# A change to a kernel

A Trainium2 kernel in Tile. Each change is traced through the code before it is run; then its result is given, and at the end why.

## The reference

~~~python
import numpy as np
import jax
import jax.numpy as jnp
def _softmax(x, axis=-1):
    return jax.nn.softmax(x, axis=axis)
def _gelu(x):
    return jax.nn.gelu(x, approximate=True)
def _silu(x):
    return jax.nn.silu(x)
def _sigmoid(x):
    return jax.nn.sigmoid(x)
def _layernorm(x, axis=-1, eps=1e-05):
    m = jnp.mean(x, axis=axis, keepdims=True)
    v = jnp.var(x, axis=axis, keepdims=True)
    return (x - m) / jnp.sqrt(v + eps)
def _scatter_add(tgt, idx, src, axis=0):
    return tgt.at[idx].add(src)
def _segment_sum(src, seg, n):
    return jax.ops.segment_sum(src, seg, n)
kernel_name = 'mk_seq_preln_d1_jaxref_r4_332231'
def setup_inputs(seed: int=0):
    np.random.seed(seed)
    _w = jnp.asarray
    def _L0_attn_setup():
        import jax, jax.numpy as jnp
        import numpy as np
        B, S, QD = (2, 1024, 512)
        H, D = (32, 64)
        INNER = H * D
        key = jax.random.key(seed)
        ks = jax.random.split(key, 6)
        scale = 1.0 / np.sqrt(QD)
        return {'hidden_states': jax.random.normal(ks[0], (B, S, QD), dtype=jnp.float32), 'Wq': jax.random.normal(ks[1], (QD, INNER), dtype=jnp.float32) * scale, 'Wk': jax.random.normal(ks[2], (QD, INNER), dtype=jnp.float32) * scale, 'Wv': jax.random.normal(ks[3], (QD, INNER), dtype=jnp.float32) * scale, 'Wo': jax.random.normal(ks[4], (INNER, QD), dtype=jnp.float32) * (1.0 / np.sqrt(INNER)), 'bo': jax.random.normal(ks[5], (QD,), dtype=jnp.float32) * 0.01}
    _L0_attn_in = _L0_attn_setup()
    def _L0_ffn_setup():
        import jax, jax.numpy as jnp
        import numpy as np
        E, TOP_K, D, H = (8, 2, 512, 352)
        B, S = (2, 512)
        key = jax.random.key(seed)
        ks = jax.random.split(key, 8)
        x = jax.random.normal(ks[0], (B, S, D), dtype=jnp.float32)
        gate_w = jax.random.normal(ks[1], (E, D), dtype=jnp.float32) * (1.0 / np.sqrt(D))
        gate_b = jax.random.normal(ks[2], (E,), dtype=jnp.float32) * 0.01
        bias = jnp.zeros((E,), dtype=jnp.float32)
        w1 = jax.random.normal(ks[3], (E, H, D), dtype=jnp.float32) * (1.0 / np.sqrt(D))
        b1 = jax.random.normal(ks[4], (E, H), dtype=jnp.float32) * 0.01
        w2 = jax.random.normal(ks[5], (E, D, H), dtype=jnp.float32) * (1.0 / np.sqrt(H))
        b2 = jax.random.normal(ks[6], (E, D), dtype=jnp.float32) * 0.01
        return {'x': x, 'gate_w': gate_w, 'gate_b': gate_b, 'bias': bias, 'w1': w1, 'b1': b1, 'w2': w2, 'b2': b2}
    _L0_ffn_in = _L0_ffn_setup()
    _d = {'L0_attn_hidden_states': _L0_attn_in['hidden_states'], 'L0_attn_Wq': _L0_attn_in['Wq'], 'L0_attn_Wk': _L0_attn_in['Wk'], 'L0_attn_Wv': _L0_attn_in['Wv'], 'L0_attn_Wo': _L0_attn_in['Wo'], 'L0_attn_bo': _L0_attn_in['bo'], 'L0_ffn_gate_w': _L0_ffn_in['gate_w'], 'L0_ffn_gate_b': _L0_ffn_in['gate_b'], 'L0_ffn_bias': _L0_ffn_in['bias'], 'L0_ffn_w1': _L0_ffn_in['w1'], 'L0_ffn_b1': _L0_ffn_in['b1'], 'L0_ffn_w2': _L0_ffn_in['w2'], 'L0_ffn_b2': _L0_ffn_in['b2']}
    _x0 = _d['L0_attn_hidden_states']
    _d['L0_attn_hidden_states'] = jax.random.normal(jax.random.fold_in(jax.random.key(seed), 1), (1, 2048, 512), dtype=_x0.dtype)
    del _x0
    return _d
def reference(L0_attn_hidden_states, L0_attn_Wq, L0_attn_Wk, L0_attn_Wv, L0_attn_Wo, L0_attn_bo, L0_ffn_gate_w, L0_ffn_gate_b, L0_ffn_bias, L0_ffn_w1, L0_ffn_b1, L0_ffn_w2, L0_ffn_b2):
    def _L0_attn_ref(hidden_states, Wq, Wk, Wv, Wo, bo):
        import jax, jax.numpy as jnp
        import numpy as np
        B, S, QD = (2, 1024, 512)
        H, D = (32, 64)
        INNER = H * D
        b, s, _ = hidden_states.shape
        def proj(W):
            return (hidden_states @ W).reshape(b, s, H, D).transpose(0, 2, 1, 3)
        q = jax.nn.relu(proj(Wq))
        k = jax.nn.relu(proj(Wk))
        v = proj(Wv)
        kv = jnp.einsum('bhsd,bhse->bhde', k, v)
        qkv = jnp.einsum('bhsd,bhde->bhse', q, kv)
        key_sum = k.sum(axis=2)
        normalizer = jnp.einsum('bhsd,bhd->bhs', q, key_sum)
        normalizer = jnp.clip(normalizer, 1e-06, None)[..., None]
        out = qkv / normalizer
        out = out.transpose(0, 2, 1, 3).reshape(b, s, INNER)
        return out @ Wo + bo
    def _L0_ffn_ref(x, gate_w, gate_b, bias, w1, b1, w2, b2):
        import jax, jax.numpy as jnp
        import numpy as np
        E, TOP_K, D, H = (8, 2, 512, 352)
        B, S = (2, 512)
        b, s, d = x.shape
        xf = x.reshape(-1, d)
        scores = xf @ gate_w.T + gate_b + bias
        top_scores, top_idx = jax.lax.top_k(scores, TOP_K)
        gates = jax.nn.softmax(top_scores, axis=-1)
        comb = jnp.sum(jax.nn.one_hot(top_idx, E, dtype=gates.dtype) * gates[..., None], axis=1)
        h = jax.nn.silu(jnp.einsum('td,ehd->teh', xf, w1) + b1)
        y = jnp.einsum('teh,edh->ted', h, w2) + b2
        out = jnp.einsum('ted,te->td', y, comb)
        return out.reshape(b, s, d)
    x = L0_attn_hidden_states
    x = x + _L0_attn_ref(_layernorm(x, axis=-1), L0_attn_Wq, L0_attn_Wk, L0_attn_Wv, L0_attn_Wo, L0_attn_bo)
    x = x + _L0_ffn_ref(_layernorm(x, axis=-1), L0_ffn_gate_w, L0_ffn_gate_b, L0_ffn_bias, L0_ffn_w1, L0_ffn_b1, L0_ffn_w2, L0_ffn_b2)
    return x
_drawn_inputs = setup_inputs
def setup_inputs(seed=0):
    import zlib
    import numpy as np
    out = dict(_drawn_inputs(seed))
    spreads = {'L0_ffn_bias': (0.0, 0.1)}
    factors = {'L0_ffn_b1': 8.0, 'L0_ffn_b2': 8.0}
    for name, (base, spread) in spreads.items():
        noise = np.random.default_rng([zlib.crc32(name.encode()), seed]).standard_normal(out[name].shape)
        drawn = base * np.exp(spread * noise) if base else spread * noise
        out[name] = jnp.asarray(drawn.astype(out[name].dtype))
    for name, factor in factors.items():
        out[name] = (out[name] * factor).astype(out[name].dtype)
    return out
~~~

## The kernel

This version passes the check below.

~~~python
from contextlib import ExitStack
import concourse.bass as bass
import concourse.tile as tile
from concourse import mybir
from concourse.bass import ds, ts
from concourse.masks import make_identity
from concourse._compat import with_exitstack
FP = mybir.dt.float32
FR = mybir.dt.float32r
BF = mybir.dt.bfloat16
I32 = mybir.dt.int32
U32 = mybir.dt.uint32
AF = mybir.ActivationFunctionType
ALU = mybir.AluOpType
AX = mybir.AxisListType
PSUM = bass.MemoryType.PSUM
DRAM = bass.MemoryType.DRAM
P = 128
N_TRASH = P
@with_exitstack
def linear_attention__then__moe_kernel(
    ctx: ExitStack,
    tc: tile.TileContext,
    x: bass.AP,
    wq: bass.AP,
    wk: bass.AP,
    wv: bass.AP,
    wo: bass.AP,
    bo: bass.AP,
    gate_w: bass.AP,
    gate_b: bass.AP,
    bias: bass.AP,
    w1: bass.AP,
    b1: bass.AP,
    w2: bass.AP,
    b2: bass.AP,
    out: bass.AP,
):
    nc = tc.nc
    S, C = x.shape
    INNER = wq.shape[1]
    E, HF = b1.shape
    D = 64
    CC = C // P
    NT = S // P
    TB = 512
    TT = TB // P
    NB = S // TB
    QW = 512
    NQ = INNER // QW
    PP = QW // P
    HQ = QW // D
    NH = -(-HF // P)
    HL = HF - (NH - 1) * P
    NTT = 2 * NT + E - 1
    J = NT
    EPS = 1e-5
    F1B = 3
    G1 = 8
    F1 = -(-(2 * G1 * P - E * (P - 1)) // P) // 2 * 2
    assert E * J == P
    const = ctx.enter_context(tc.tile_pool(name="const", bufs=1))
    fp1 = ctx.enter_context(tc.tile_pool(name="fp1", bufs=1))
    dram = ctx.enter_context(tc.tile_pool(name="dram", bufs=1, space=DRAM))
    ps = ctx.enter_context(tc.tile_pool(name="ps", bufs=2, space=PSUM))
    KB = 256
    W1N = E * CC * HF
    W2N = E * NH * C
    AREA = 2 * W1N + W2N
    area = const.tile([P, AREA], FR, name="area")
    def region(kb, n):
        return area[:, kb * KB : kb * KB + n]
    xT = [
        region(k0, 16 * KB).rearrange("p (l c s) -> p l c s", l=2, c=CC) for k0 in (0, 16, 32, 88)
    ]
    slot_s = [
        region(k0, 16 * KB).rearrange("p (c l n) -> p c l n", c=CC, l=2) for k0 in (48, 104)
    ]
    slot_n = [
        region(k0, 16 * KB).rearrange("p (c l n) -> p c l n", c=CC, l=2) for k0 in (64, 120)
    ]
    kvt = region(80, 4 * KB).rearrange("p (l a b) -> p l a b", l=2, a=PP)
    stage = region(84, 4 * KB).rearrange("p (l n) -> p l n", l=2)
    wos = [region(k0, 4 * KB).rearrange("p (l n) -> p l n", l=2) for k0 in (80, 84)]
    w1a = [
        area[:, l * W1N : (l + 1) * W1N].rearrange("p (e c h) -> p e c h", e=E, c=CC)
        for l in range(2)
    ]
    w1f = [area[:, l * W1N : (l + 1) * W1N] for l in range(2)]
    w2h = area[:, 2 * W1N :].rearrange("p (e k n) -> p e k n", e=E, k=NH)
    xnd = dram.tile([NT, P, 2, C], FR, name="xnd")
    kvd = dram.tile([NQ, P, 2, PP, P], FR, name="kvd")
    x1d = dram.tile([NT, P, C], FP, name="x1d")
    w1d = dram.tile([2, P, W1N], FR, name="w1d")
    xg_d = dram.tile([S, C + E], FP, name="xg_d")
    xg_1 = dram.tile([G1 * P, C + E], FP, name="xg_1")
    hd = dram.tile([F1, P, HF], FP, name="hd")
    def acc_bank(name):
        return ps.tile([P, 512], FP, tag="acc", bufs=4, name=name)
    def mm_bank(name):
        return ps.tile([P, 512], FP, tag="mm", bufs=2, name=name)
    def aux_bank(name):
        return ps.tile([P, 512], FP, tag="aux", bufs=2, name=name)
    def mm3(o, lhs, rhs, start, stop):
        (lh, ll), (rh, rl) = lhs, rhs
        nc.tensor.matmul(o, lh, rh, start=start, stop=False)
        nc.tensor.matmul(o, lh, rl, start=False, stop=False)
        nc.tensor.matmul(o, ll, rh, start=False, stop=stop)
    def split(hi, lo, src):
        nc.scalar.copy(hi, src)
        nc.vector.tensor_sub(lo, src, hi.bitcast(FP))
    def words(engine, o, i):
        engine.dma_start(o.bitcast(FP), i.bitcast(FP))
    ident = const.tile([P, P], FP, name="ident")
    make_identity(nc, ident)
    eps = const.tile([P, 1], FP, name="eps")
    nc.vector.memset(eps, EPS)
    nc.scalar.activation(const.tile([P, 1], FP, tag="sd", bufs=2, name="sd"), eps, AF.Sqrt)
    rc = ctx.enter_context(tc.tile_pool(name="rc", bufs=1))
    frp = ctx.enter_context(tc.tile_pool(name="frp", bufs=1))
    attn = ExitStack()
    fpb = attn.enter_context(tc.tile_pool(name="fpb", bufs=1))
    frw = attn.enter_context(tc.tile_pool(name="frw", bufs=1))
    xs = {}
    def load_x(t):
        xs[t] = fpb.tile([P, C], FP, tag="x", bufs=3, name="xt")
        nc.sync.dma_start(xs[t], x[ts(t, P), :])
    raws = {}
    def raw_load(key, src):
        raws[key] = fpb.tile([P, 512], FP, tag="raw", bufs=4, name="raw")
        nc.sync.dma_start(raws[key], src)
    def raw_split(key, hi, lo):
        split(hi, lo, raws.pop(key))
    load_x(0)
    for c in range(CC):
        raw_load(("k", 0, c), wk[ts(c, P), ts(0, QW)])
    load_x(1)
    def norm(xt, dst, on_act=False):
        st = const.tile([P, 6], FP, tag="st", bufs=2, name="st")
        nc.vector.bn_stats(st, xt)
        mv = const.tile([P, 2], FP, tag="mv", bufs=2, name="mv")
        nc.vector.bn_aggr(mv, st)
        sd = const.tile([P, 1], FP, tag="sd", bufs=2, name="sd")
        nc.scalar.activation(sd, mv[:, 1:2], AF.Sqrt, bias=eps)
        rs = const.tile([P, 1], FP, tag="rs", bufs=2, name="rs")
        nc.vector.reciprocal(rs, sd)
        if on_act:
            mr = const.tile([P, 1], FP, tag="mr", bufs=2, name="mr")
            nc.vector.tensor_scalar(mr, mv[:, 0:1], rs, -1.0, ALU.mult, ALU.mult)
            nc.scalar.activation(dst, xt, AF.Identity, bias=mr, scale=rs)
        else:
            nc.vector.tensor_scalar(dst, xt, mv[:, 0:1], rs, ALU.subtract, ALU.mult)
    def transpose4(src, name):
        tp = aux_bank(name)
        tp3 = tp.rearrange("p (c s) -> p c s", c=4)
        for c in range(4):
            nc.tensor.transpose(tp3[:, c, :], src[:, ts(c, P)], ident)
        return tp3
    xns, gacc, kts, kacc = {}, {}, {}, {}
    def a_norm(t):
        xn = fpb.tile([P, C], FP, tag="xn", bufs=3, name="xn")
        norm(xs.pop(t), xn)
        xns[t] = frw.tile([P, 2, C], FR, tag="xs", bufs=3, name="xn_hl")
        split(xns[t][:, 0, :], xns[t][:, 1, :], xn)
        words(nc.sync, xnd[t], xns[t])
        tp3 = transpose4(xn, "xtp")
        b, tt = divmod(t, TT)
        split(xT[b][:, 0, :, ts(tt, P)], xT[b][:, 1, :, ts(tt, P)], tp3)
    def a_xn(s):
        xns[s] = frw.tile([P, 2, C], FR, tag="xs", bufs=3, name="xn_hl")
        words(nc.sync, xns[s], xnd[s % NT])
    def xt_parts(t, c):
        b, tt = divmod(t, TT)
        return xT[b][:, 0, c, ts(tt, P)], xT[b][:, 1, c, ts(tt, P)]
    def parts(slot, c):
        return slot[:, c, 0, :], slot[:, c, 1, :]
    def a_k(s):
        j, t = divmod(s, NT)
        pk = mm_bank("pk")
        for c in range(CC):
            mm3(pk, xt_parts(t, c), parts(slot_s[j % 2], c), c == 0, c == CC - 1)
        k = frp.tile([P, 2, QW], FR, tag="kk", bufs=2, name="k")
        nc.scalar.activation(k[:, 0, :], pk, AF.Relu)
        nc.vector.scalar_tensor_tensor(
            k[:, 1, :], pk, 0.0, k[:, 0, :].bitcast(FP), ALU.max, ALU.subtract
        )
        kts[s] = k
        if t == 0:
            kacc[j] = fpb.tile([P, QW], FP, tag="kacc", bufs=2, name="kacc")
            nc.vector.tensor_scalar_max(kacc[j], pk, 0.0)
        else:
            nc.vector.scalar_tensor_tensor(kacc[j], pk, 0.0, kacc[j], ALU.max, ALU.add)
    def a_g(s):
        j, t = divmod(s, NT)
        if t == 0:
            gacc[j] = [acc_bank(f"g{c}") for c in range(CC)]
        k, xn = kts.pop(s), xns.pop(s)
        for c in range(CC):
            mm3(
                gacc[j][c], (xn[:, 0, ts(c, P)], xn[:, 1, ts(c, P)]), (k[:, 0, :], k[:, 1, :]),
                t == 0, t == NT - 1,
            )
        if t == NT - 1:
            for c in range(CC):
                split(slot_n[1][:, c, 0, :], slot_n[1][:, c, 1, :], gacc[j][c])
    ksb = {}
    def a_kv(j):
        pkv = aux_bank("pkv").rearrange("p (a b) -> p a b", a=PP)
        for p in range(PP):
            for c in range(CC):
                w, g = slot_n[0][:, c], slot_n[1][:, c]
                mm3(
                    pkv[:, p, :], (w[:, 0, ts(p, P)], w[:, 1, ts(p, P)]),
                    (g[:, 0, ts(p, P)], g[:, 1, ts(p, P)]), c == 0, c == CC - 1,
                )
        for r in range(0, P, D):
            o = slice(r, r + D)
            split(kvt[o, 0, :, o], kvt[o, 1, :, o], pkv[o, :, o])
        words(nc.sync, kvd[j], kvt)
        pks = aux_bank("pks")
        nc.tensor.matmul(pks, ones, kacc[j], start=True, stop=True)
        ksb[j] = fpb.tile([P, QW], FP, tag="ksb", bufs=NQ, name="ksb")
        nc.scalar.copy(ksb[j], pks)
    qs, qTs, x1s, xn2s, x2Ts, ms = {}, {}, {}, {}, {}, {}
    def b_x1(s):
        j, t = divmod(s, NT)
        x1s[s] = fpb.tile([P, C], FP, tag="x1", bufs=4, name="x1")
        if j == 0:
            nc.sync.dma_start(x1s[s], x[ts(t, P), :])
            nc.gpsimd.tensor_add(x1s[s], x1s[s], bo_b)
        else:
            nc.sync.dma_start(x1s[s], x1d[t])
    def b_q(s):
        j, t = divmod(s, NT)
        pq = mm_bank("pq")
        for c in range(CC):
            mm3(pq, xt_parts(t, c), parts(slot_s[j % 2], c), c == 0, c == CC - 1)
        q = fpb.tile([P, QW], FP, tag="x", bufs=3, name="q")
        nc.scalar.activation(q, pq, AF.Relu)
        qs[s] = q
    def b_n(s):
        j, t = divmod(s, NT)
        q = qs[s]
        q3 = q.rearrange("p (h d) -> p h d", h=HQ)
        qk = fpb.tile([P, QW], FP, tag="kacc", bufs=2, name="qk")
        (nc.gpsimd if j == NQ - 1 else nc.vector).tensor_mul(qk, q, ksb[j])
        n = rc.tile([P, HQ, 1], FP, tag="n", bufs=2, name="n")
        nc.vector.tensor_reduce(n, qk.rearrange("p (h d) -> p h d", h=HQ), AX.X, ALU.add)
        nc.vector.tensor_scalar_max(n, n, 1e-6)
        nc.vector.reciprocal(n, n)
        qn = fpb.tile([P, QW], FP, tag="xn", bufs=3, name="qn")
        nc.vector.tensor_tensor(
            qn.rearrange("p (h d) -> p h d", h=HQ), q3, n.to_broadcast([P, HQ, D]), ALU.mult
        )
        qs[s] = qn
    def b_t(s):
        tp3 = transpose4(qs.pop(s), "qtp")
        qT = frw.tile([P, 2, PP, P], FR, tag="xs", bufs=3, name="qT")
        split(qT[:, 0], qT[:, 1], tp3)
        qTs[s] = qT
    def b_m(j, p):
        if p == 0:
            ms[j] = frp.tile([P, 2, PP, P], FR, tag="kk", bufs=2, name="kv_sb")
            words(nc.sync, ms[j], kvd[j])
        kv, w = ms[j], wos[p % 2]
        raw_split(("o", j, p), w[:, 0, :], w[:, 1, :])
        pm = aux_bank("pm")
        mm3(pm, (kv[:, 0, p, :], kv[:, 1, p, :]), (w[:, 0, :], w[:, 1, :]), True, True)
        m = slot_n[j % 2][:, p]
        split(m[:, 0, :], m[:, 1, :], pm)
    def b_o(s):
        j, t = divmod(s, NT)
        po = acc_bank("po")
        qT = qTs.pop(s)
        for p in range(PP):
            mm3(po, (qT[:, 0, p, :], qT[:, 1, p, :]), parts(slot_n[j % 2], p), p == 0, p == PP - 1)
        x1 = x1s[s]
        nc.vector.tensor_add(x1, x1, po)
        if j < NQ - 1:
            nc.sync.dma_start(x1d[t], x1s.pop(s))
        else:
            nc.sync.dma_start(out[ts(t, P), :], x1)
            xn2 = fp1.tile([P, C], FP, tag="f1", bufs=F1B, name="xn2")
            norm(x1s.pop(s), xn2, on_act=True)
            nc.sync.dma_start(xg_d[ts(t, P), 0:C], xn2)
            if t < G1:
                nc.sync.dma_start(xg_1[ts(t, P), 0:C], xn2)
            xn2s[t] = xn2
    def b_t2(t):
        tp3 = transpose4(xn2s.pop(t), "x2tp")
        x2T = frp.tile([P, CC, P], FP, tag="kk", bufs=2, name="x2T")
        nc.scalar.copy(x2T, tp3)
        x2Ts[t] = x2T
    route, mks = {}, {}
    def b_s(t):
        x2T = x2Ts.pop(t)
        pg = acc_bank("pg")
        for c in range(CC):
            nc.tensor.matmul(pg[:, 0:E], x2T[:, c, :], gw[:, c, :], start=c == 0, stop=c == CC - 1)
        sc = rc.tile([P, E], FP, tag="sc", bufs=2, name="sc")
        nc.vector.tensor_add(sc, pg[:, 0:E], gsum)
        top = rc.tile([P, 8], FP, tag="top", bufs=2, name="top")
        nc.vector.max(top, sc)
        at = rc.tile([P, 8], U32, tag="at", bufs=2, name="at")
        nc.vector.max_index(at, top, sc)
        ef = rc.tile([P, 2, 1], FP, tag="ef", bufs=3, name="ef")
        nc.vector.tensor_copy(ef[:, :, 0], at[:, 0:2])
        mk = rc.tile([P, 2, E], BF, tag="mk", bufs=TT + 2, name="mk")
        nc.vector.tensor_tensor(
            mk, iota8.to_broadcast([P, 2, E]), ef.to_broadcast([P, 2, E]), ALU.is_equal
        )
        nc.vector.tensor_sub(dif[:, t : t + 1], top[:, 0:1], top[:, 1:2])
        m = rc.tile([P, E], BF, tag="m", bufs=2, name="m")
        nc.vector.tensor_add(m, mk[:, 0, :], mk[:, 1, :])
        route[t], mks[t] = (ef, m), mk
    def b_r(t):
        ef, m = route[t]
        mk = mks[t]
        pr = acc_bank("pr")
        nc.tensor.matmul(pr[:, 0:E], upper, m, start=True, stop=False)
        nc.tensor.matmul(pr[:, 0:E], ones_bf, macc, start=False, stop=True)
        nc.vector.tensor_add(macc, macc, m)
        mr = rc.tile([P, 2, E], FP, tag="mr", bufs=2, name="mr")
        nc.vector.tensor_tensor(
            mr, mk, pr[:, 0:E].rearrange("p (a e) -> p a e", a=1).to_broadcast([P, 2, E]), ALU.mult
        )
        rk = rc.tile([P, 2, 1], FP, tag="rk", bufs=2, name="rk")
        nc.vector.tensor_reduce(rk, mr, AX.X, ALU.add)
        jf = rc.tile([P, 2, 1], FP, tag="jf", bufs=2, name="jf")
        nc.vector.tensor_scalar(jf, rk, 1.0 / P, -(P - 1) / (2.0 * P), ALU.mult, ALU.add)
        nc.vector.tensor_scalar(jf, jf, 12582912.0, 12582912.0, ALU.add, ALU.subtract)
        pos = rc.tile([P, 2, 1], FP, tag="pos", bufs=2, name="pos")
        nc.vector.scalar_tensor_tensor(pos, jf, -float(P), rk, ALU.mult, ALU.add)
        ej = rc.tile([P, 2, 1], FP, tag="ej", bufs=2, name="ej")
        nc.vector.scalar_tensor_tensor(ej, ef, float(J), jf, ALU.mult, ALU.add)
        oh = frp.tile([P, 2, 2, P], FR, tag="hT", bufs=2, name="oh")
        for n in range(2):
            nc.gpsimd.tensor_scalar(oh[:, n, 0, :], iota, ej[:, n, :], None, ALU.is_equal)
            nc.gpsimd.tensor_scalar(
                oh[:, n, 1, :], iota, pos[:, n, :], tok1[:, t : t + 1], ALU.is_equal, ALU.mult
            )
        route[t] = oh
    tabs = {}
    ptab = {}
    def b_tab(t):
        g, first, last = (0, 0, G1 - 1) if t < G1 else (1, G1, NT - 1)
        if t == first:
            ptab[g] = acc_bank("ptab")
        oh = route.pop(t)
        for n in range(2):
            nc.tensor.matmul(
                ptab[g][:, 0:P], oh[:, n, 0, :], oh[:, n, 1, :],
                start=(t == first and n == 0), stop=(t == last and n == 1),
            )
        if t == last:
            tabs[g] = rc.tile([P, P], FR, name=f"tab{g}")
            nc.scalar.copy(tabs[g], ptab.pop(g)[:, 0:P])
    def b_gates(b):
        g = rc.tile([P, 2, TT], FP, tag="g", bufs=2, name="g")
        for n in range(2):
            nc.scalar.activation(g[:, n, :], dif[:, ts(b, TT)], AF.Sigmoid, scale=1.0 - 2.0 * n)
        for tt in range(TT):
            t = b * TT + tt
            mk = mks[t]
            cb = rc.tile([P, E], FP, tag="cb", bufs=2, name="cb")
            nc.vector.tensor_scalar(cb, mk[:, 0, :], g[:, 0, tt : tt + 1], None, ALU.mult)
            nc.vector.scalar_tensor_tensor(
                cb, mk[:, 1, :], g[:, 1, tt : tt + 1], cb, ALU.mult, ALU.add
            )
            nc.sync.dma_start(xg_d[ts(t, P), C : C + E], cb)
            if t < G1:
                nc.sync.dma_start(xg_1[ts(t, P), C : C + E], cb)
    ones = fpb.tile([P, P], FP, name="ones")
    nc.gpsimd.memset(ones, 1.0)
    ones_bf = rc.tile([P, P], BF, name="ones_bf")
    nc.gpsimd.memset(ones_bf, 1.0)
    upper = rc.tile([P, P], BF, name="upper")
    nc.gpsimd.affine_select(
        out=upper, in_=ones_bf, compare_op=ALU.is_gt, fill=0.0, base=0, pattern=[[1, P]],
        channel_multiplier=-1,
    )
    def temp():
        return fp1.tile([P, C + E], FP, tag="f1", bufs=F1B, name="temp")
    def iota_fp(name, shape, pattern, base, mult, dt=FP):
        ti = temp()[:, 0 : shape[1]].bitcast(I32)
        nc.gpsimd.iota(ti, pattern=pattern, base=base, channel_multiplier=mult)
        tf = rc.tile(shape, dt, name=name)
        nc.gpsimd.tensor_copy(tf, ti)
        return tf
    iota = iota_fp("iota", [P, P], [[1, P]], 0, 0, BF)
    iota8 = iota[:, 0:E].rearrange("p (a e) -> p a e", a=1)
    tok1 = iota_fp("tok1", [P, NT], [[P, NT]], 1, 1)
    part = iota_fp("part", [P, 1], [[0, 1]], 0, 1)
    e_of = rc.tile([P, 1], FP, name="e_of")
    nc.vector.tensor_scalar(e_of, part, 1.0 / J, -(J - 1) / (2.0 * J), ALU.mult, ALU.add)
    nc.vector.tensor_scalar(e_of, e_of, 12582912.0, 12582912.0, ALU.add, ALU.subtract)
    j_of = rc.tile([P, 1], FP, name="j_of")
    nc.vector.scalar_tensor_tensor(j_of, e_of, -float(J), part, ALU.mult, ALU.add)
    j128 = rc.tile([P, 1], FP, name="j128")
    nc.vector.tensor_scalar_mul(j128, j_of, float(P))
    j128f = rc.tile([P, 1], FP, name="j128f")
    nc.vector.tensor_scalar_add(j128f, j128, float(P - 1))
    trow = rc.tile([P, 1], FP, name="trow")
    nc.vector.tensor_scalar_add(trow, part, float(S + 1))
    j01 = const.tile([P, 2], FP, name="j01")
    for n in range(2):
        nc.vector.tensor_scalar(j01[:, n : n + 1], j_of, float(n), None, ALU.is_equal)
    e_bf = rc.tile([P, 1], BF, name="e_bf")
    nc.vector.tensor_copy(e_bf, e_of)
    same = rc.tile([P, E], FP, name="same")
    nc.vector.tensor_scalar(same, iota[:, 0:E], e_of, None, ALU.is_equal)
    pick = rc.tile([P, E, J], BF, name="pick")
    nc.vector.memset(pick, 0.0)
    nc.vector.tensor_copy(
        pick[:, :, 0:2], same.rearrange("p (e a) -> p e a", a=1).to_broadcast([P, E, 2])
    )
    macc = rc.tile([P, E], BF, name="macc")
    nc.vector.memset(macc, 0.0)
    dif = rc.tile([P, NT], FP, name="dif")
    gb = temp()[:, 0 : 2 * E].rearrange("p (l e) -> p l e", l=2)
    nc.gpsimd.dma_start(gb[:, 0, :], gate_b.partition_broadcast(P))
    nc.gpsimd.dma_start(gb[:, 1, :], bias.partition_broadcast(P))
    gsum = const.tile([P, E], FP, name="gsum")
    nc.gpsimd.tensor_add(gsum, gb[:, 0, :], gb[:, 1, :])
    gw = rc.tile([P, CC, E], FP, name="gw")
    nc.gpsimd.dma_start(gw, gate_w.rearrange("(c p) e -> p c e", p=P))
    bo_b = fpb.tile([P, C], FP, name="bo_b")
    nc.gpsimd.dma_start(bo_b, bo.partition_broadcast(P))
    b1m = const.tile([P, HF], FR, name="b1m")
    b1r = temp()[:, 0:HF]
    for e in range(E):
        nc.gpsimd.dma_start(b1r[e * J : (e + 1) * J, :], b1[e].partition_broadcast(J))
    b1h = temp()[:, 0:HF]
    nc.gpsimd.tensor_copy(b1m, b1r)
    nc.gpsimd.tensor_copy(b1h, b1m.bitcast(FP))
    nc.gpsimd.tensor_sub(b1r, b1r, b1h)
    nc.gpsimd.tensor_scalar(b1h, b1h, j01[:, 0:1], None, ALU.mult)
    nc.gpsimd.tensor_scalar(b1r, b1r, j01[:, 1:2], None, ALU.mult)
    nc.gpsimd.tensor_add(b1m, b1h, b1r)
    nc.gpsimd.memset(area[:, 80 * KB : 84 * KB].bitcast(FP), 0.0)
    trash = temp()[:, 0:C]
    nc.gpsimd.memset(trash, 0.0)
    nc.gpsimd.dma_start(out[S : S + N_TRASH, :], trash)
    for c in range(CC):
        raw_split(("k", 0, c), slot_s[0][:, c, 0, :], slot_s[0][:, c, 1, :])
    a_norm(0)
    n_w1 = W1N // 512
    for s in range(NQ * NT):
        j, t = divmod(s, NT)
        if j == 0:
            if t + 2 < NT:
                load_x(t + 2)
            if t + 1 < NT:
                a_norm(t + 1)
        if s + 1 >= NT and s + 1 < NQ * NT:
            a_xn(s + 1)
        if t == 8 and j + 1 < NQ:
            for c in range(CC):
                raw_load(("k", j + 1, c), wk[ts(c, P), ts(j + 1, QW)])
        if t in (9, 10, 11, 12) and j + 1 < NQ:
            c = t - 9
            w = slot_s[(j + 1) % 2]
            raw_split(("k", j + 1, c), w[:, c, 0, :], w[:, c, 1, :])
        if t == 9 and j == NQ - 1:
            for c in range(CC):
                raw_load(("q", 0, c), wq[ts(c, P), ts(0, QW)])
        if t in (10, 11, 12, 13) and j == NQ - 1:
            c = t - 10
            raw_split(("q", 0, c), slot_s[0][:, c, 0, :], slot_s[0][:, c, 1, :])
        if t == 12:
            for c in range(CC):
                raw_load(("v", j, c), wv[ts(c, P), ts(j, QW)])
        if t in (13, 14):
            for c in (2 * t - 26, 2 * t - 25):
                raw_split(("v", j, c), slot_n[0][:, c, 0, :], slot_n[0][:, c, 1, :])
        w = s - NT
        if 0 <= w < n_w1:
            if w == 0:
                raw_load(("w1", 0), w1[:, ts(0, 512)])
            raw_split(("w1", w), stage[:, 0, :], stage[:, 1, :])
            for l in range(2):
                words(nc.sync, w1d[l][:, ts(w, 512)], stage[:, l, :])
            if w + 1 < n_w1:
                raw_load(("w1", w + 1), w1[:, ts(w + 1, 512)])
        a_k(s)
        if s:
            a_g(s - 1)
        if j and t == 2:
            a_kv(j - 1)
    b_x1(0)
    b_x1(1)
    a_g(NQ * NT - 1)
    def load_o(j, p):
        raw_load(("o", j, p), wo[j * QW + p * P : j * QW + (p + 1) * P, :])
    def load_w1(l, e):
        n = CC * HF
        words(nc.gpsimd, w1f[l][:, e * n : (e + 1) * n], w1d[l][:, e * n : (e + 1) * n])
    def tail(s):
        t2 = s - (NQ - 1) * NT
        for lag, f in ((3, b_t2), (4, b_s), (5, b_r), (6, b_tab)):
            if 0 <= t2 - lag < NT:
                f(t2 - lag)
                if f is b_s and (t2 - lag) % TT == TT - 1:
                    b_gates((t2 - lag) // TT)
    NI = NTT + NTT % 2
    idx = const.tile([P, 2, NI], I32, name="idx")
    eid = const.tile([1, NI], I32, name="eid")
    sel2 = const.tile([P, NI, 1], FR, name="sel2")
    emask = const.tile([P, NI, E], BF, name="emask")
    taken = rc.tile([P, 1], FP, name="taken")
    def assign(g):
        i0, i1 = ((0, F1), (F1, NI))[g]
        n = i1 - i0
        wide = rc.tile([P, E, J], BF, tag="wide", bufs=1, name="wide")
        nc.vector.tensor_copy(
            wide, macc.rearrange("p (e a) -> p e a", a=1).to_broadcast([P, E, J])
        )
        pn = acc_bank("pn")
        nc.tensor.matmul(
            pn[:, 0:1], wide.rearrange("p e j -> p (e j)"), ones_bf[:, 0:1], start=True, stop=True
        )
        used = rc.tile([P, 1], FP, tag="used", bufs=2, name="used")
        if g == 0:
            nc.vector.tensor_tensor(used, pn[:, 0:1], j128f, ALU.is_gt)
        else:
            nc.vector.tensor_tensor(used, pn[:, 0:1], j128, ALU.is_gt)
            nc.vector.tensor_sub(used, used, taken)
        pi = acc_bank("pi")
        used_bf = rc.tile([P, 1], BF, tag="used_bf", bufs=2, name="used_bf")
        nc.vector.tensor_copy(used_bf, used)
        nc.tensor.matmul(pi[:, 0:1], upper, used_bf, start=True, stop=True)
        nth = rc.tile([P, 1], FP, tag="nth", bufs=2, name="nth")
        nc.vector.tensor_copy(nth, pi[:, 0:1])
        sel = rc.tile([P, NI], FR, tag="sel", bufs=1, name="sel")[:, 0:n]
        nc.vector.tensor_scalar(sel, iota[:, 0:n], nth, used, ALU.is_equal, ALU.mult)
        sel_bf = rc.tile([P, NI], BF, tag="sel_bf", bufs=1, name="sel_bf")[:, 0:n]
        nc.vector.tensor_scalar(sel_bf, iota[:, 0:n], nth, used, ALU.is_equal, ALU.mult)
        if g == 0:
            nc.vector.tensor_scalar(taken, nth, float(F1), used, ALU.is_lt, ALU.mult)
        pt = acc_bank("pt")
        for k in range(g + 1):
            nc.tensor.matmul(pt[:, 0:n], tabs[k], sel, start=k == 0, stop=k == g)
        nc.vector.tensor_scalar(idx[:, 0, i0:i1], pt[:, 0:n], 1.0, 0.0, ALU.subtract, ALU.max)
        pad = rc.tile([P, NI], FP, tag="pad", bufs=1, name="pad")[:, 0:n]
        nc.vector.tensor_scalar(pad, pt[:, 0:n], 0.0, trow, ALU.is_equal, ALU.mult)
        nc.vector.scalar_tensor_tensor(
            idx[:, 1, i0:i1], pt[:, 0:n], -1.0, pad, ALU.add, ALU.add
        )
        pe = acc_bank("pe")
        nc.tensor.matmul(pe[0:1, 0:n], e_bf, sel_bf, start=True, stop=True)
        nc.vector.tensor_copy(eid[:, i0:i1], pe[0:1, 0:n])
        po2 = mm_bank("po2")
        nc.tensor.matmul(
            po2[:, 0:n], pick.rearrange("p e j -> p (e j)"), sel_bf, start=True, stop=True
        )
        nc.scalar.copy(sel2[:, i0:i1, 0], po2[:, 0:n])
        sele = rc.tile([P, NI, E], BF, tag="sele", bufs=1, name="sele")[:, 0:n]
        nc.vector.tensor_tensor(
            sele, sel_bf.rearrange("p (i a) -> p i a", a=1).to_broadcast([P, n, E]),
            same.rearrange("p (a e) -> p a e", a=1).to_broadcast([P, n, E]), ALU.mult,
        )
        pm = mm_bank("pm")
        nc.tensor.matmul(
            pm[:, 0 : n * E], ones_bf, sele.rearrange("p i e -> p (i e)"), start=True, stop=True
        )
        nc.scalar.copy(emask[:, i0:i1].rearrange("p i e -> p (i e)"), pm[:, 0 : n * E])
    NS = NQ * NT
    for s in range(NS + 2):
        j, t = divmod(s, NT)
        if s + 2 < NS:
            b_x1(s + 2)
        if s < NS:
            b_q(s)
            b_n(s)
        if s == 0:
            for p in range(PP):
                load_o(0, p)
        if s == 1:
            a_kv(NQ - 1)
            for p in range(PP):
                b_m(0, p)
        if 2 <= s < NS + 2:
            b_o(s - 2)
        if 1 <= s < NS + 1:
            b_t(s - 1)
        if j < NQ - 1:
            if t == 4:
                for c in range(CC):
                    raw_load(("q", j + 1, c), wq[ts(c, P), ts(j + 1, QW)])
            if t in (5, 6, 7, 8):
                c = t - 5
                w = slot_s[(j + 1) % 2]
                raw_split(("q", j + 1, c), w[:, c, 0, :], w[:, c, 1, :])
            if t == 9:
                for p in range(PP):
                    load_o(j + 1, p)
            if t in (10, 11, 12, 13):
                b_m(j + 1, t - 10)
        tail(s)
        if s == (NQ - 1) * NT + G1 - 1 + 6:
            assign(0)
        for l, e, t0 in (
            (0, 0, 5), (0, 1, 5), (1, 1, 6), (1, 2, 6), (1, 3, 7), (1, 4, 7), (1, 5, 8), (1, 6, 8),
            (1, 7, 9), (0, 2, 9), (0, 3, 10), (0, 4, 10), (0, 5, 13), (0, 6, 13), (0, 7, 14), (1, 0, 14),
        ):
            if s == (NQ - 1) * NT + t0:
                load_w1(l, e)
    attn.close()
    cw = ctx.enter_context(tc.tile_pool(name="cw", bufs=1, reuse_waits="tile"))
    w2l = cw.tile([P, E, NH, C], FR, name="w2l")
    raw2 = {}
    def load_w2(e, k):
        n = P if k < NH - 1 else HL
        raw2[e, k] = cw.tile([P, C], FP, tag="y", bufs=2, name="raw2")
        nc.sync.dma_start(raw2[e, k][:n, :], w2[e, k * P : k * P + n, :])
        if k == NH - 1:
            nc.sync.dma_start(raw2[e, k][n : n + 1, :], b2[e : e + 1, :])
    def split_w2(e, k):
        n = P if k < NH - 1 else HL + 1
        split(w2h[:n, e, k, :], w2l[:n, e, k, :], raw2.pop((e, k))[:n, :])
    pieces = [(e, k) for e in range(E) for k in range(NH)]
    def prep_w2(n):
        for i in range(n):
            if pieces:
                load_w2(*pieces[0])
                split_w2(*pieces.pop(0))
    HB = 2
    hbuf = cw.tile([P, HB, NH * P], FP, name="hbuf")
    nc.vector.memset(hbuf[:, :, HF:], 0.0)
    nc.vector.memset(hbuf[:, :, HF : HF + 1], 1.0)
    gates = const.tile([P, NI], FP, name="gates")
    xgs, xgTs, hTs, hslot = {}, {}, {}, {}
    n_h = 0
    def c_e(i):
        return ds(
            nc.values_load(
                eid[0:1, i : i + 1], engines=[mybir.EngineType.PE], min_val=0, max_val=E - 1,
                skip_runtime_bounds_check_because="it is the number of one of the E experts, or 0",
            ),
            1,
        )
    def c_x(i):
        xg = fp1.tile([P, C + E], FP, tag="f1", bufs=F1B, name="xg")
        rows = xg_1 if i < F1 else xg_d
        nc.gpsimd.indirect_dma_start(
            xg, None, rows[:, :], bass.IndirectOffsetOnAxis(idx[:, 0, i : i + 1].bitcast(U32), 0)
        )
        xgs[i] = xg
    def c_t(i):
        xg = xgs.pop(i)
        tp3 = transpose4(xg, "xgtp")
        xgT = frp.tile([P, 2, CC, P], FR, tag="kk", bufs=2, name="xgT")
        split(xgT[:, 0], xgT[:, 1], tp3)
        xgTs[i] = xgT
        ge = const.tile([P, E], FP, tag="ge", bufs=2, name="ge")
        nc.vector.tensor_mul(ge, xg[:, C : C + E], emask[:, i, :])
        nc.vector.tensor_reduce(gates[:, i : i + 1], ge, AX.X, ALU.add)
    def h_slot(i):
        nonlocal n_h
        hslot[i] = hbuf[:, n_h % HB, :]
        n_h += 1
        return hslot[i]
    def c_h(i):
        e = c_e(i)
        xgT = xgTs.pop(i)
        ph = mm_bank("ph")
        for c in range(CC):
            mm3(
                ph[:, 0:HF], (xgT[:, 0, c, :], xgT[:, 1, c, :]), (w1a[0][:, e, c, :], w1a[1][:, e, c, :]),
                c == 0, False,
            )
        nc.tensor.matmul(
            ph[:, 0:HF], sel2[:, i, :].to_broadcast([P, P]), b1m, start=False, stop=True
        )
        nc.scalar.activation(h_slot(i)[:, 0:HF], ph[:, 0:HF], AF.Silu)
    def h_out(i):
        nc.sync.dma_start(hd[i], hslot.pop(i)[:, 0:HF])
    def h_in(i):
        nc.sync.dma_start(h_slot(i)[:, 0:HF], hd[i])
    def c_ht(i):
        h = hslot.pop(i)
        tp = aux_bank("htp").rearrange("p (k s) -> p k s", k=4)
        for k in range(NH):
            nc.tensor.transpose(tp[:, k, :], h[:, ts(k, P)], ident)
        hT = frp.tile([P, 2, NH, P], FR, tag="hT", bufs=2, name="hT")
        split(hT[:, 0], hT[:, 1], tp[:, 0:NH, :])
        hTs[i] = hT
    def c_y(i):
        e = c_e(i)
        hT = hTs.pop(i)
        py = acc_bank("py")
        for k in range(NH):
            n = P if k < NH - 1 else HL + 1
            mm3(
                py, (hT[:n, 0, k, :], hT[:n, 1, k, :]), (w2h[:n, e, k, :], w2l[:n, e, k, :]),
                k == 0, k == NH - 1,
            )
        ys = cw.tile([P, C], FP, tag="y", bufs=2, name="ys")
        nc.vector.tensor_scalar(ys, py, gates[:, i : i + 1], None, ALU.mult)
        nc.gpsimd.indirect_dma_start(
            out[:, :], bass.IndirectOffsetOnAxis(idx[:, 1, i : i + 1].bitcast(U32), 0), ys, None,
            compute_op=ALU.add,
        )
    c_x(0)
    c_x(1)
    c_t(0)
    for i in range(F1):
        if i % 2 == 0 and NS + 2 + i // 2 < NS + 6:
            tail(NS + 2 + i // 2)
        if i == F1 - 1:
            assign(1)
        c_h(i)
        h_out(i)
        if i + 1 < F1:
            c_t(i + 1)
        if i + 2 < F1:
            c_x(i + 2)
        prep_w2(3)
    prep_w2(len(pieces))
    lead = 3
    for i in range(lead):
        h_in(i)
        c_ht(i)
        if i == 0:
            c_x(F1)
            c_x(F1 + 1)
        c_y(i)
    c_t(F1)
    late = lead
    for i in range(F1, NTT + 1):
        if i < NTT:
            c_h(i)
        if i + 1 < NTT:
            c_t(i + 1)
        if i + 2 < NTT:
            c_x(i + 2)
        if i > F1:
            c_y(i - 1)
        if i % 2 == 0 and late < F1:
            h_in(late)
            c_ht(late)
            c_y(late)
            late += 1
        if i < NTT:
            c_ht(i)
_SHAPE = (1, 2048, 512)
def kernel(**inputs):
    import numpy as np
    import concourse.bacc as bacc
    from concourse.bass_utils import run_bass_kernel_spmd
    a = {n: np.asarray(v) for n, v in inputs.items()}
    x = a["L0_attn_hidden_states"]
    w1 = a["L0_ffn_w1"]
    e, h, d = w1.shape
    given = {
        "x": x.reshape(x.shape[0] * x.shape[1], x.shape[2]),
        "wq": a["L0_attn_Wq"],
        "wk": a["L0_attn_Wk"],
        "wv": a["L0_attn_Wv"],
        "wo": a["L0_attn_Wo"],
        "bo": a["L0_attn_bo"],
        "gate_w": a["L0_ffn_gate_w"].T,
        "gate_b": a["L0_ffn_gate_b"],
        "bias": a["L0_ffn_bias"],
        "w1": w1.reshape(e, h, d // P, P).transpose(3, 0, 2, 1).reshape(P, -1),
        "b1": a["L0_ffn_b1"],
        "w2": a["L0_ffn_w2"].transpose(0, 2, 1),
        "b2": a["L0_ffn_b2"],
    }
    nc = bacc.Bacc(
        "TRN2", target_bir_lowering=False, num_devices=1, dynamic_dma_scratch_size=2048
    )
    arrays, args = {}, []
    for name, v in given.items():
        v = np.ascontiguousarray(v)
        arrays[f"in_{name}"] = v
        args.append(
            nc.dram_tensor(f"in_{name}", v.shape, mybir.dt.from_np(v.dtype), kind="ExternalInput").ap()
        )
    rows = _SHAPE[1] + N_TRASH
    args.append(nc.dram_tensor("out_0", (rows, _SHAPE[2]), FP, kind="ExternalOutput").ap())
    with tile.TileContext(nc) as tc:
        linear_attention__then__moe_kernel(tc, *args)
    r = run_bass_kernel_spmd(nc, [arrays], core_ids=[0])
    return r.results[0]["out_0"][: _SHAPE[1]].reshape(_SHAPE)
~~~

## The check

Each version is built for the chip and then run in the instruction-level simulator with its race detector on. The run must end, and the outputs must be finite and agree with the reference within bounds. A version can fail by a data race, a semaphore race, a deadlock, NaN or inf, wrong values, a read of memory that it has not written, or a refusal by the build. The simulator fills memory that was never written with NaN and refuses most reads of bytes that still belong to an earlier tile. Tile gives a tile its slot at its first write; tiles of one tag take their slots in the order in which the code first writes them, while other ready work may be reordered; a deadlock over slots is found when the kernel is built.

## Change 1, to the kernel above

~~~diff
--- before.py
+++ after.py
@@ -1,4 +1,5 @@
 from contextlib import ExitStack
+from itertools import chain, repeat
 import concourse.bass as bass
 import concourse.tile as tile
 from concourse import mybir
@@ -135,7 +136,7 @@
     for c in range(CC):
         raw_load(("k", 0, c), wk[ts(c, P), ts(0, QW)])
     load_x(1)
-    def norm(xt, dst, on_act=False):
+    def norm(xt, dst):
         st = const.tile([P, 6], FP, tag="st", bufs=2, name="st")
         nc.vector.bn_stats(st, xt)
         mv = const.tile([P, 2], FP, tag="mv", bufs=2, name="mv")
@@ -144,12 +145,19 @@
         nc.scalar.activation(sd, mv[:, 1:2], AF.Sqrt, bias=eps)
         rs = const.tile([P, 1], FP, tag="rs", bufs=2, name="rs")
         nc.vector.reciprocal(rs, sd)
-        if on_act:
-            mr = const.tile([P, 1], FP, tag="mr", bufs=2, name="mr")
-            nc.vector.tensor_scalar(mr, mv[:, 0:1], rs, -1.0, ALU.mult, ALU.mult)
-            nc.scalar.activation(dst, xt, AF.Identity, bias=mr, scale=rs)
-        else:
-            nc.vector.tensor_scalar(dst, xt, mv[:, 0:1], rs, ALU.subtract, ALU.mult)
+        nc.vector.tensor_scalar(dst, xt, mv[:, 0:1], rs, ALU.subtract, ALU.mult)
+    def norm_act(xt, total, dst):
+        nm = const.tile([P, 1], FP, tag="nm", bufs=2, name="nm")
+        nc.vector.tensor_scalar_mul(nm, total, -1.0 / C)
+        ss = const.tile([P, 1], FP, tag="ss", bufs=2, name="ss")
+        nc.scalar.activation(dst, xt, AF.Square, bias=nm, accum_out=ss)
+        sd = const.tile([P, 1], FP, tag="sd", bufs=2, name="sd")
+        nc.scalar.activation(sd, ss, AF.Sqrt, bias=eps, scale=1.0 / C)
+        rs = const.tile([P, 1], FP, tag="rs", bufs=2, name="rs")
+        nc.vector.reciprocal(rs, sd)
+        nr = const.tile([P, 1], FP, tag="nr", bufs=2, name="nr")
+        nc.vector.tensor_mul(nr, nm, rs)
+        nc.scalar.activation(dst, xt, AF.Identity, bias=nr, scale=rs)
     def transpose4(src, name):
         tp = aux_bank(name)
         tp3 = tp.rearrange("p (c s) -> p c s", c=4)
@@ -243,7 +251,7 @@
         q = qs[s]
         q3 = q.rearrange("p (h d) -> p h d", h=HQ)
         qk = fpb.tile([P, QW], FP, tag="kacc", bufs=2, name="qk")
-        (nc.gpsimd if j == NQ - 1 else nc.vector).tensor_mul(qk, q, ksb[j])
+        nc.vector.tensor_mul(qk, q, ksb[j])
         n = rc.tile([P, HQ, 1], FP, tag="n", bufs=2, name="n")
         nc.vector.tensor_reduce(n, qk.rearrange("p (h d) -> p h d", h=HQ), AX.X, ALU.add)
         nc.vector.tensor_scalar_max(n, n, 1e-6)
@@ -274,14 +282,16 @@
         qT = qTs.pop(s)
         for p in range(PP):
             mm3(po, (qT[:, 0, p, :], qT[:, 1, p, :]), parts(slot_n[j % 2], p), p == 0, p == PP - 1)
-        x1 = x1s[s]
-        nc.vector.tensor_add(x1, x1, po)
+        x1 = x1s.pop(s)
         if j < NQ - 1:
-            nc.sync.dma_start(x1d[t], x1s.pop(s))
+            nc.vector.tensor_add(x1, x1, po)
+            nc.sync.dma_start(x1d[t], x1)
         else:
+            total = const.tile([P, 1], FP, tag="total", bufs=2, name="total")
+            nc.vector.scalar_tensor_tensor(x1, po, 1.0, x1, ALU.mult, ALU.add, accum_out=total)
             nc.sync.dma_start(out[ts(t, P), :], x1)
             xn2 = fp1.tile([P, C], FP, tag="f1", bufs=F1B, name="xn2")
-            norm(x1s.pop(s), xn2, on_act=True)
+            norm_act(x1, total, xn2)
             nc.sync.dma_start(xg_d[ts(t, P), 0:C], xn2)
             if t < G1:
                 nc.sync.dma_start(xg_1[ts(t, P), 0:C], xn2)
@@ -305,7 +315,7 @@
         nc.vector.max_index(at, top, sc)
         ef = rc.tile([P, 2, 1], FP, tag="ef", bufs=3, name="ef")
         nc.vector.tensor_copy(ef[:, :, 0], at[:, 0:2])
-        mk = rc.tile([P, 2, E], BF, tag="mk", bufs=TT + 2, name="mk")
+        mk = rc.tile([P, 2, E], BF, tag="mk", bufs=NT - G1 + 4, name="mk")
         nc.vector.tensor_tensor(
             mk, iota8.to_broadcast([P, 2, E]), ef.to_broadcast([P, 2, E]), ALU.is_equal
         )
@@ -335,8 +345,8 @@
         nc.vector.scalar_tensor_tensor(ej, ef, float(J), jf, ALU.mult, ALU.add)
         oh = frp.tile([P, 2, 2, P], FR, tag="hT", bufs=2, name="oh")
         for n in range(2):
-            nc.gpsimd.tensor_scalar(oh[:, n, 0, :], iota, ej[:, n, :], None, ALU.is_equal)
-            nc.gpsimd.tensor_scalar(
+            nc.vector.tensor_scalar(oh[:, n, 0, :], iota, ej[:, n, :], None, ALU.is_equal)
+            nc.vector.tensor_scalar(
                 oh[:, n, 1, :], iota, pos[:, n, :], tok1[:, t : t + 1], ALU.is_equal, ALU.mult
             )
         route[t] = oh
@@ -355,21 +365,26 @@
         if t == last:
             tabs[g] = rc.tile([P, P], FR, name=f"tab{g}")
             nc.scalar.copy(tabs[g], ptab.pop(g)[:, 0:P])
-    def b_gates(b):
-        g = rc.tile([P, 2, TT], FP, tag="g", bufs=2, name="g")
+    def b_gates(last):
+        t0 = 0 if last < G1 else G1
+        n_t = last + 1 - t0
+        g = rc.tile([P, 2, NT - G1], FP, tag="g", bufs=1, name="g")
         for n in range(2):
-            nc.scalar.activation(g[:, n, :], dif[:, ts(b, TT)], AF.Sigmoid, scale=1.0 - 2.0 * n)
-        for tt in range(TT):
-            t = b * TT + tt
-            mk = mks[t]
-            cb = rc.tile([P, E], FP, tag="cb", bufs=2, name="cb")
-            nc.vector.tensor_scalar(cb, mk[:, 0, :], g[:, 0, tt : tt + 1], None, ALU.mult)
+            nc.scalar.activation(
+                g[:, n, 0:n_t], dif[:, t0 : last + 1], AF.Sigmoid, scale=1.0 - 2.0 * n
+            )
+        cb = rc.tile([P, NT - G1, E], FP, tag="cb", bufs=1, name="cb")
+        for t in range(t0, last + 1):
+            mk, i = mks[t], t - t0
+            nc.vector.tensor_scalar(cb[:, i], mk[:, 0, :], g[:, 0, i : i + 1], None, ALU.mult)
             nc.vector.scalar_tensor_tensor(
-                cb, mk[:, 1, :], g[:, 1, tt : tt + 1], cb, ALU.mult, ALU.add
+                cb[:, i], mk[:, 1, :], g[:, 1, i : i + 1], cb[:, i], ALU.mult, ALU.add
             )
-            nc.sync.dma_start(xg_d[ts(t, P), C : C + E], cb)
-            if t < G1:
-                nc.sync.dma_start(xg_1[ts(t, P), C : C + E], cb)
+        for rows in (xg_d, xg_1) if last < G1 else (xg_d,):
+            nc.sync.dma_start(
+                rows[t0 * P : (last + 1) * P, C : C + E].rearrange("(t p) e -> p t e", p=P),
+                cb[:, 0:n_t],
+            )
     ones = fpb.tile([P, P], FP, name="ones")
     nc.gpsimd.memset(ones, 1.0)
     ones_bf = rc.tile([P, P], BF, name="ones_bf")
@@ -500,8 +515,8 @@
         for lag, f in ((3, b_t2), (4, b_s), (5, b_r), (6, b_tab)):
             if 0 <= t2 - lag < NT:
                 f(t2 - lag)
-                if f is b_s and (t2 - lag) % TT == TT - 1:
-                    b_gates((t2 - lag) // TT)
+                if f is b_s and t2 - lag in (G1 - 1, NT - 1):
+                    b_gates(t2 - lag)
     NI = NTT + NTT % 2
     idx = const.tile([P, 2, NI], I32, name="idx")
     eid = const.tile([1, NI], I32, name="eid")
@@ -525,6 +540,7 @@
         else:
             nc.vector.tensor_tensor(used, pn[:, 0:1], j128, ALU.is_gt)
             nc.vector.tensor_sub(used, used, taken)
+        yield
         pi = acc_bank("pi")
         used_bf = rc.tile([P, 1], BF, tag="used_bf", bufs=2, name="used_bf")
         nc.vector.tensor_copy(used_bf, used)
@@ -537,6 +553,7 @@
         nc.vector.tensor_scalar(sel_bf, iota[:, 0:n], nth, used, ALU.is_equal, ALU.mult)
         if g == 0:
             nc.vector.tensor_scalar(taken, nth, float(F1), used, ALU.is_lt, ALU.mult)
+        yield
         pt = acc_bank("pt")
         for k in range(g + 1):
             nc.tensor.matmul(pt[:, 0:n], tabs[k], sel, start=k == 0, stop=k == g)
@@ -559,12 +576,15 @@
             sele, sel_bf.rearrange("p (i a) -> p i a", a=1).to_broadcast([P, n, E]),
             same.rearrange("p (a e) -> p a e", a=1).to_broadcast([P, n, E]), ALU.mult,
         )
+        yield
         pm = mm_bank("pm")
         nc.tensor.matmul(
             pm[:, 0 : n * E], ones_bf, sele.rearrange("p i e -> p (i e)"), start=True, stop=True
         )
         nc.scalar.copy(emask[:, i0:i1].rearrange("p i e -> p (i e)"), pm[:, 0 : n * E])
+        yield
     NS = NQ * NT
+    steps = chain(assign(0), assign(1), repeat(None))
     for s in range(NS + 2):
         j, t = divmod(s, NT)
         if s + 2 < NS:
@@ -597,8 +617,8 @@
             if t in (10, 11, 12, 13):
                 b_m(j + 1, t - 10)
         tail(s)
-        if s == (NQ - 1) * NT + G1 - 1 + 6:
-            assign(0)
+        if s >= NS - 2:
+            next(steps)
         for l, e, t0 in (
             (0, 0, 5), (0, 1, 5), (1, 1, 6), (1, 2, 6), (1, 3, 7), (1, 4, 7), (1, 5, 8), (1, 6, 8),
             (1, 7, 9), (0, 2, 9), (0, 3, 10), (0, 4, 10), (0, 5, 13), (0, 6, 13), (0, 7, 14), (1, 0, 14),
@@ -707,8 +727,8 @@
     for i in range(F1):
         if i % 2 == 0 and NS + 2 + i // 2 < NS + 6:
             tail(NS + 2 + i // 2)
-        if i == F1 - 1:
-            assign(1)
+        if i >= F1 - 1:
+            next(steps)
         c_h(i)
         h_out(i)
         if i + 1 < F1:
@@ -721,10 +741,11 @@
     for i in range(lead):
         h_in(i)
         c_ht(i)
-        if i == 0:
+        c_y(i)
+        next(steps)
+        if i == lead - 2:
             c_x(F1)
             c_x(F1 + 1)
-        c_y(i)
     c_t(F1)
     late = lead
     for i in range(F1, NTT + 1):
@@ -779,7 +800,7 @@
         )
     rows = _SHAPE[1] + N_TRASH
     args.append(nc.dram_tensor("out_0", (rows, _SHAPE[2]), FP, kind="ExternalOutput").ap())
-    with tile.TileContext(nc) as tc:
+    with tile.TileContext(nc, schedule_with_timeline_sim=True) as tc:
         linear_attention__then__moe_kernel(tc, *args)
     r = run_bass_kernel_spmd(nc, [arrays], core_ids=[0])
     return r.results[0]["out_0"][: _SHAPE[1]].reshape(_SHAPE)
~~~

### Trace

**Step 1. The diff in order.**
- `itertools` import.
- `norm` loses `on_act` and the const tag `mr`. `norm_act` adds the const tags `nm`, `ss`, `nr` (two slots each).
- `b_n`: `qk` is always on Vector.
- `b_o`: last pass uses `scalar_tensor_tensor(... accum_out=total)`, new tag `total`.
- `mk`: 6 slots become 12.
- `b_r`: the two `oh` writes move from GpSimd to Vector.
- `b_gates`: per half instead of per four tiles. `g` and `cb` are single-slot, with one DMA per DRAM table.
- `tail`: gates at tiles 7 and 15.
- `assign` becomes a generator with four yields, driven by `steps`. Starts move from s=61 to s=62, and from one call at i=7 to steps at i=7 and in the lead loop.
- `c_x(F1)` and `c_x(F1+1)` move after `c_y(1)`.
- `schedule_with_timeline_sim=True`.

**Step 2. Constants.** NQ=4, NT=16, NS=64, E=8, J=16, G1=8. F1: 2048-1016=1032, nine blocks, rounded down to even, 8. NTT=39, NI=40.

**Step 3. `norm_act`.** `total` is the sum of the new x1 and `nm` is -mean. `Square` with bias `nm` gives (x-mean)² into `dst`, and its row sum into `ss`. `Sqrt` with scale 1/C and bias eps gives the deviation. `nr` is -mean/deviation, and `Identity` with `scale=rs, bias=nr` is the normalised row. The Square result in `dst` is overwritten before any reader is traced. Scale and bias pointers are [P,1] fp32. In `b_o` only `po` is in PSUM, so the rule of at most one PSUM tensor input on VectorE in the Trainium skill's PSUM page holds. `po * 1.0 + x1` has the value of the old add.

**Step 4. Vector replacing GpSimd.** `iota` is bf16, and the pointer scalars `ej`, `pos`, `tok1` are fp32, both of one dtype as the Trainium skill's VectorE page asks. Everything starts at partition 0, so no quadrant mismatch appears. Output `oh` is FR, as `sel` already is from Vector. Closed.

**Step 5. `mk` and `b_gates`.** `b_gates(7)` runs at t2=11, when tiles 0 to 7 have `mk`. Tile 12 takes the slot of tile 0, whose readers are already traced. `b_gates(15)` at t2=19 reads tiles 8 to 15, eight live in twelve slots. `n_t` is 8 both times, so `g[P,2,8]` and `cb[P,8,8]` are filled. The DRAM side `[1024, 8]` viewed as p,t,e is [128,8,8], matching `cb[:, 0:8]`. `xg_1` rows 0 to 1023 receive gates at s=59, before `c_x(0)`. `xg_d` has both halves at tail(67), which is i=0 of the F1 loop (66 + i//2: i=0 gives 66, i=2 gives 67). So correct that: tail(67) is at i=2, still ahead of `c_x(F1)`.

**Step 6. Space, in bytes with 32-byte padding.** const: area 139264, ident 512, b1m 1408, idx 320, eid, sel2 and gates 480, emask 640, small tiles 672; 143296. fp1 6240. rc about 5632 with the larger `mk` and `cb`. frp 14336. cw: w2l 49152, y 4096, hbuf 3072; 56320, above fpb+frw at 55808. Total 225824. 224 KiB is 229376, less the 2048 scratch named in the build is 227328. Some 1500 bytes remain, with growth near 600.

**Step 7. Generator order.** Calls at s=62,63,64,65 run the four segments of `assign(0)`. Segment 3 writes idx, eid, sel2, and segment 4 writes emask, before `c_x(0)` and `c_t(0)`. The fifth call, at i=7, resumes `assign(0)` past its last yield and enters `assign(1)` segment 1. Tail(69) at i=6 has finished `b_r(15)` and `b_tab(15)`, so `macc` and `tabs[1]` are complete. Lead 0 runs segment 2. Lead 1 runs segment 3, writing idx[F1:], and only then `c_x(8)`, `c_x(9)`. Lead 2 runs segment 4, writing emask, then `c_t(8)`. Every read follows its writer.

**Step 8. PSUM slots.** `ptab[1]` is opened at s=62 and held to i=6. Meanwhile `po`, `pg`, `pr`, `pn`, `pi`, `pt`, `pe` pass through the other three acc banks, each evacuated by instructions that do not need `ptab[1]`. `ptab[0]` was held the same length across `po`, `pg` and `pr`. `pm` and `po2` take mm banks and are copied out within their segment. No cycle found.

**Step 9. Is `macc` the right count for `assign(0)`?** Segment 1 copies `macc` at s=62, after tail(62) with t2=14, which ran `b_r(9)`. So `macc` counts tiles 0 to 9, while `tabs[0]` holds only tiles 0 to 7. A block called full by `j128f` because of tiles 8 or 9 would have empty entries in `pt`, sent to the trash rows, and `taken` would keep `assign(1)` from serving them. Before the change the copy stood at s=61, after `b_r(8)`: nine tiles, so the same mismatch of one tile already existed and met the bounds. Now it is two.

**Step 10. Size of that.** Only the first eight full blocks count, roughly the first four experts, each near 256 entries after eight tiles. A loss needs an expert with fewer than 128(j+1) entries after eight tiles and at least that many after ten. With growth of some 32 per tile, that is an expert between about 205 and 256, or above about 307. The range from about 228 to 256 was already exposed. The counts come from drawn data and cannot be formed from the code, and neither can the bounds. The loss would be finite values in rows of tiles 8 and 9.

**Step 11. f1 slots and scheduling.** `c_x(8)` and `c_x(9)` need two of three slots, and earlier `xg` tiles up to 7 were read by `c_t(7)` at i=6. The lead loop's `c_y` reads nothing that `c_x(8)` or `c_x(9)` writes, so the later position leaves no unwritten read. The new scheduling flag alters the order of ready work; tracked dependencies remain. The Trainium skill does not say more about it.

**Step 12. Weighing.** Build, memory, ordering and slots hold as traced. The riskiest new access is the read of `macc` in segment 1 at s=62; no line closes it fully, and it can lose contributions of tiles 8 and 9 as wrong values. The former version carried the same gap with one tile and stayed within bounds, so the forecast leans narrowly to a pass, with wrong values as the clear alternative.

Verdict before the run: it passes the check (chance of passing: 54 in 100).

### Result

The version gave wrong values.

~~~text
output 0 (1, 2048, 512): relative error 7.900e-02 (under 2e-2 is asked for); farthest at (0, 1142, 218): -1.015741229057312 for -3.0902390480041504
~~~

## Trying a fix

Step 9 found this: segment 1 copies `macc` after `b_r(9)`, against a `tabs[0]` of tiles 0 to 7. The farthest row, 1142, lies in tile 8, which fits a lost contribution. The repair must take the count at `b_r(7)`, which also removes the older one-tile gap.

~~~diff
--- before.py
+++ after.py
@@ -302,5 +302,5 @@
         nc.scalar.copy(x2T, tp3)
         x2Ts[t] = x2T
-    route, mks = {}, {}
+    route, mks, wides = {}, {}, {}
     def b_s(t):
         x2T = x2Ts.pop(t)
@@ -331,4 +331,10 @@
         nc.tensor.matmul(pr[:, 0:E], ones_bf, macc, start=False, stop=True)
         nc.vector.tensor_add(macc, macc, m)
+        if t in (G1 - 1, NT - 1):
+            wide = rc.tile([P, E, J], BF, tag="wide", bufs=1, name="wide")
+            nc.vector.tensor_copy(
+                wide, macc.rearrange("p (e a) -> p e a", a=1).to_broadcast([P, E, J])
+            )
+            wides[0 if t < G1 else 1] = wide
         mr = rc.tile([P, 2, E], FP, tag="mr", bufs=2, name="mr")
         nc.vector.tensor_tensor(
@@ -527,8 +533,5 @@
         i0, i1 = ((0, F1), (F1, NI))[g]
         n = i1 - i0
-        wide = rc.tile([P, E, J], BF, tag="wide", bufs=1, name="wide")
-        nc.vector.tensor_copy(
-            wide, macc.rearrange("p (e a) -> p e a", a=1).to_broadcast([P, E, J])
-        )
+        wide = wides.pop(g)
         pn = acc_bank("pn")
         nc.tensor.matmul(
~~~

The first count now covers exactly tiles 0 to 7, as `tabs[0]` does. Their 2048 entries give at least nine full blocks, so all eight early ones are full and nothing is lost through `taken`. The tag `wide` keeps one slot: its second write, in `b_r(15)`, follows the matmul at s=62 in program order. No space is added. What remains is an unseen second fault under the changed scheduling, which seems unlikely. Chance of passing: 90 in 100.

The patched version passed the check.

The run confirms that the repaired version stays within bounds; the patched version was not run on a chip. It cures the fault: the first block count and `tabs[0]` now cover the same tiles. It gives up no part of the change, as the four segments of `assign` keep their places. The second copy of `macc` moves from i=7 to `b_r(15)` at i=4; no run tested that move alone.

## Why change 1 failed

The rule comes from the code: the block counts used by `assign(0)` must include no tile that its table lacks, because `taken` keeps `assign(1)` from serving a block again. No line protected this before the change. The original copied `macc` at s=61, after `b_r(8)`, and that one-tile gap stayed within bounds on the drawn data. The arithmetic would give a chip the same wrong rows.

The trace in hindsight. Steps 9 and 10 reached the cause. Step 12 went wrong by taking the original's pass as evidence for a gap twice as wide: "The former version carried the same gap with one tile and stayed within bounds".

Step 10's own bands argued the other way. They come from growth in proportion to an expert's count, not from the flat 32 per tile that step 10 names, which would give 192 to 256 and 320 to 384. With proportional growth, ten tiles instead of nine newly expose roughly 205 to 228 entries and 307 to 341 after eight tiles. A crossing among the early experts was therefore plausible, and each one drops an expert's term for the affected tokens.

The exact counts are not printed, but `taken` shows that nothing recovers a lost entry. A broken invariant with no line that closes it should have outweighed the data's luck.

To carry over. When a change delays or splits a routine that reads a running accumulator, recount which iterations the accumulator holds at the new point and compare them with the table used beside it. A gap that passed on one set of data is no margin for a wider one.
